# A change to a kernel

A Trainium2 kernel in Tile for eight cores. Each change is traced through the code before it is run; then its result is given, and at the end why.

## The inputs

From the reference program:

~~~python
kernel_name = 'mk_seq_postln_d1_jaxref_r8_343fdb'
_drawn_inputs = setup_float32
def setup_float32(seed: int=0):
    np.random.seed(seed)
    _w = jnp.asarray
    def _L0_attn_setup():
        import jax, jax.numpy as jnp
        import numpy as np
        NUM_HEADS = 16
        HIDDEN = 128
        HEAD_DIM = HIDDEN // NUM_HEADS
        B, L = (2, 256)
        key = jax.random.key(0)
        ks = jax.random.split(key, 5)
        scale = 1.0 / np.sqrt(HIDDEN)
        return {'x': jax.random.normal(ks[0], (B, L, HIDDEN), dtype=jnp.float32), 'Wq': jax.random.normal(ks[1], (HIDDEN, HIDDEN), dtype=jnp.float32) * scale, 'Wk': jax.random.normal(ks[2], (HIDDEN, HIDDEN), dtype=jnp.float32) * scale, 'Wv': jax.random.normal(ks[3], (HIDDEN, HIDDEN), dtype=jnp.float32) * scale, 'Wo': jax.random.normal(ks[4], (HIDDEN, HIDDEN), dtype=jnp.float32) * scale}
    _L0_attn_in = _L0_attn_setup()
    def _L0_ffn_setup():
        import jax, jax.numpy as jnp
        import numpy as np
        B, L, D = (2, 128, 128)
        HID, E, K = (256, 8, 2)
        key = jax.random.key(0)
        ks = jax.random.split(key, 4)
        std = 0.02
        return {'x': jax.random.normal(ks[0], (B, L, D), dtype=jnp.float32), 'router_scale': jnp.ones((D,), dtype=jnp.float32), 'router_w': jax.random.normal(ks[1], (D, E), dtype=jnp.float32) * std, 'gating_w': jax.random.normal(ks[2], (E, 2, HID, D), dtype=jnp.float32) * std, 'linear_w': jax.random.normal(ks[3], (E, HID, D), dtype=jnp.float32) * std, 'per_expert_scale': jnp.ones((E,), dtype=jnp.float32)}
    _L0_ffn_in = _L0_ffn_setup()
    _d = {'L0_attn_x': _L0_attn_in['x'], 'L0_attn_Wq': _L0_attn_in['Wq'], 'L0_attn_Wk': _L0_attn_in['Wk'], 'L0_attn_Wv': _L0_attn_in['Wv'], 'L0_attn_Wo': _L0_attn_in['Wo'], 'L0_ffn_router_scale': _L0_ffn_in['router_scale'], 'L0_ffn_router_w': _L0_ffn_in['router_w'], 'L0_ffn_gating_w': _L0_ffn_in['gating_w'], 'L0_ffn_linear_w': _L0_ffn_in['linear_w'], 'L0_ffn_per_expert_scale': _L0_ffn_in['per_expert_scale']}
    _x0 = _d['L0_attn_x']
    _d['L0_attn_x'] = jax.random.normal(jax.random.fold_in(jax.random.key(0), 1), (1, 2048, 128), dtype=_x0.dtype)
    del _x0
    return _d
def setup_float32(seed=0):
    import zlib
    import numpy as np
    out = dict(_drawn_inputs(seed))
    spreads = {'L0_ffn_router_scale': (1.0, 0.6), 'L0_ffn_per_expert_scale': (1.0, 0.6)}
    factors = {'L0_attn_Wq': 3.459,
     'L0_ffn_router_w': 8.0,
     'L0_ffn_gating_w': 8.0,
     'L0_ffn_linear_w': 8.0}
    for name, (base, spread) in spreads.items():
        noise = np.random.default_rng([zlib.crc32(name.encode()), seed]).standard_normal(out[name].shape)
        drawn = base * np.exp(spread * noise) if base else spread * noise
        out[name] = jnp.asarray(drawn.astype(out[name].dtype))
    for name, factor in factors.items():
        out[name] = (out[name] * factor).astype(out[name].dtype)
    return out
def setup_inputs():
    return {k: jnp.asarray(v).astype(jnp.bfloat16) for k, v in setup_float32(0).items()}
~~~

## The kernel

This version passes the check below. Lines that stand in the diff are not repeated here, as marked.

~~~python
import numpy as np
import ml_dtypes
import concourse.bass as bass
import concourse.tile as tile
from concourse import mybir
from concourse.libnrt import (
    PhysicalAddress,
    get_dma_mask_from_physical,
    logical_to_physical_core_id,
)
BF = mybir.dt.bfloat16
F32 = mybir.dt.float32
F16 = mybir.dt.float16
SCALE = 0.125
ALU = mybir.AluOpType
ACT = mybir.ActivationFunctionType
N = 8
P = 128
E = 8
def input_shard_spec():
    return {"L0_attn_x": (None, ("core_a", "core_b", "hbm"), None)}
def chip_plan(arm):
    node = arm.node_id_4 & 1
    base = arm.logical - arm.logical % N
    me = arm.logical % N
    phys = [logical_to_physical_core_id(base + r, node, trn_type="TRN2") for r in range(N)]
    assert phys[me] % 8 == arm.pa.pnc
    return me, phys
def dst_of(ap, phys, sem):
    pa = PhysicalAddress.from_phys(phys)
    return bass.Dst(ap, rid=pa.rid, pnc=pa.pnc, write_sem=sem)
def bits(mask, n, taken):
    out = 0
    for e in range(16):
        if n and (mask >> e) & 1 and not (taken >> e) & 1:
            out |= 1 << e
            n -= 1
    assert n == 0
    return out
def spread_masks(me, phys):
    taken, masks = 0, {}
    far = [r for r in range(N) if get_dma_mask_from_physical(phys[me], phys[r]) != 0xFFFF]
    for r in far + [r for r in range(N) if r not in far]:
        m = bits(get_dma_mask_from_physical(phys[me], phys[r]), 2, taken)
        taken |= m
        masks[r] = m
# ... lines 47 to 60 stand in the diff
    out = outs[0][0]
    v, s, g, pe = nc.vector, nc.scalar, nc.gpsimd, nc.tensor
# ... lines 63 to 167 stand in the diff
                masks = spread_masks(me, phys)
                tr = []
                for r in range(N):
                    m = masks[r]
                    if r > me:
                        tr.append(bass.RemoteDMATransfer(dma_engine_mask=m, srcs=[mine[:]], dsts=[dst_of(slots[:, me, :], phys[r], cc.sems[0].sem)]))
                    else:
# ... lines 175 to 319 stand in the diff
~~~

## The check

Each version is built for the chip and then run in the instruction-level simulator with its race detector on. The run must end, and the outputs must be finite and agree with the reference within bounds. A version can fail by a data race, a semaphore race, a deadlock, NaN or inf, wrong values, a read of memory that it has not written, or a refusal by the build. The simulator fills memory that was never written with NaN and refuses most reads of bytes that still belong to an earlier tile. Tile gives a tile its slot at its first write; tiles of one tag take their slots in the order in which the code first writes them, while other ready work may be reordered; a deadlock over slots is found when the kernel is built. The race detector takes semaphore waits and drains, with what follows from them, as order. Queue order serves between TensorE's matmuls and transposes, except in the row-tile case below; on another engine it does not order a compute instruction's write after an earlier compute instruction's read, whatever the distance. It also counts as data races, when nothing orders them, two engines on one PSUM bank and 32-partition quadrant, reads included; two matmuls from different row tiles of one tiling mode into one bank and quadrant; and two Pool instructions in which different Q7 cores both read or both write the same 16 partitions, the cores being counted from each operand's start partition. A wait on an engine's compute instruction covers its earlier compute instructions. Most reads of SBUF or PSUM bytes last written under another tensor's name are refused, padding included.

## Change 1, to the kernel above

~~~diff
--- before.py
+++ after.py
@@ -47,14 +47,13 @@
     return masks
 def const_table():
     i = np.arange(P)
-    ident = np.eye(P, dtype=np.float32)
-    causal = (i[:, None] <= i[None, :]).astype(np.float32)
+    causal = (i[:, None] % 64 <= np.arange(64)[None, :]).astype(np.float32)
     block = (i[:, None] // 8 == np.arange(16)[None, :]).astype(np.float32)
     block = np.repeat(block[:, :, None], 9, axis=2).reshape(P, 144)
     hm = ((i[:, None] // 8) % 4 == np.arange(4)[None, :]).astype(np.float32)
-    iota = np.tile(np.arange(8)[None, :], (P, 1)).astype(np.float32)
-    pad = np.zeros((P, 4), np.float32)
-    return np.concatenate([ident, causal, block, hm, iota, pad], axis=1).astype(ml_dtypes.bfloat16)
+    iota = np.tile(np.arange(8)[None, :], (P, 2)).astype(np.float32)
+    pad = np.zeros((P, 28), np.float32)
+    return np.concatenate([causal, block, hm, iota, pad], axis=1).astype(ml_dtypes.bfloat16)
 def kernel(tc, ins, outs):
     nc = tc.nc
     x = ins["L0_attn_x"][0]
@@ -63,105 +62,100 @@
     with (
         tc.tile_pool(name="sb", bufs=1) as sb,
         tc.tile_pool(name="wk", bufs=3) as wk,
-        tc.tile_pool(name="ps", bufs=4, space=bass.MemoryType.PSUM) as ps,
+        tc.tile_pool(name="pA", bufs=4, space=bass.MemoryType.PSUM) as pA,
+        tc.tile_pool(name="pB", bufs=2, space=bass.MemoryType.PSUM) as pB,
+        tc.tile_pool(name="pY", bufs=2, space=bass.MemoryType.PSUM) as pY,
     ):
+        def bank(name, pool=pA):
+            return pool.tile([P, 512], F32, tag="t", name=name)
+        def bankh(name, dt=BF, pool=pB):
+            return pool.tile([P, 1024], dt, tag="t", name=name)
         cst_d = nc.inline_tensor(const_table(), name="cst")
-        cst = sb.tile([P, 128 + 128 + 144 + 4 + 8 + 4], BF, name="cst")
+        cst = sb.tile([P, 256], BF, name="cst")
         xr = sb.tile([P, 2, P], BF, name="xr")
         wst = sb.tile([P, 4, P], BF, name="wst")
-        nc.sync.dma_start(out=xr[:], in_=x.rearrange("(i p) d -> p i d", p=P))
-        nc.scalar.dma_start(out=cst[:], in_=cst_d[:, :])
-        for k, nm in enumerate(["Wk", "Wv", "Wq", "Wo"]):
-            eng = nc.sync if k % 2 == 0 else nc.scalar
-            eng.dma_start(out=wst[:, k, :], in_=ins["L0_attn_" + nm][:, :])
-        ident, causal = cst[:, 0:128], cst[:, 128:256]
-        block, hmask, iota = cst[:, 256:400], cst[:, 400:404], cst[:, 404:412]
-        gw = sb.tile([P, E, 4, P], BF, name="gw")
+        gw = sb.tile([P, E, 2, 2, P], BF, name="gw")
         lw = sb.tile([P, E, 2, P], BF, name="lw")
-        gsrc = ins["L0_ffn_gating_w"][:].rearrange("e t (c p) d -> p e (t c) d", p=P)
-        lsrc = ins["L0_ffn_linear_w"][:].rearrange("e (c p) d -> p e c d", p=P)
         rw = sb.tile([P, E], BF, name="rw")
         rs = sb.tile([P, 1], BF, name="rs")
         pes = sb.tile([P, E], BF, name="pes")
+        gsrc = ins["L0_ffn_gating_w"][:].rearrange("e t (p c) d -> p (e t) (c d)", c=2)
+        lsrc = ins["L0_ffn_linear_w"][:].rearrange("e (p c) d -> p e (c d)", c=2)
+        nc.sync.dma_start(out=xr[:], in_=x.rearrange("(i p) d -> p i d", p=P))
+        nc.scalar.dma_start(out=wst[:, 0, :], in_=ins["L0_attn_Wk"][:, :])
+        nc.sync.dma_start(out=wst[:, 2, :], in_=ins["L0_attn_Wv"][:, :])
+        nc.scalar.dma_start(out=wst[:, 1, :], in_=ins["L0_attn_Wq"][:, :])
+        nc.sync.dma_start(out=cst[:], in_=cst_d[:, :])
+        nc.sync.dma_start(out=wst[:, 3, :], in_=ins["L0_attn_Wo"][:, :])
         for q in range(4):
-            nc.sync.dma_start(out=gw[:, 2 * q : 2 * q + 2], in_=gsrc[:, 2 * q : 2 * q + 2])
-        nc.sync.dma_start(out=rw[:], in_=ins["L0_ffn_router_w"][:, :])
-        nc.sync.dma_start(out=rs[:], in_=ins["L0_ffn_router_scale"][:].unsqueeze(1))
-        nc.sync.dma_start(out=pes[:], in_=ins["L0_ffn_per_expert_scale"][:].unsqueeze(0).to_broadcast([P, E]))
+            nc.sync.dma_start(
+                out=gw[:, 2 * q : 2 * q + 2].rearrange("p e t c d -> p (e t) (c d)"), in_=gsrc[:, 4 * q : 4 * q + 4]
+            )
         for q in range(2):
-            nc.sync.dma_start(out=lw[:, 4 * q : 4 * q + 4], in_=lsrc[:, 4 * q : 4 * q + 4])
+            nc.sync.dma_start(
+                out=lw[:, 4 * q : 4 * q + 4].rearrange("p e c d -> p e (c d)"), in_=lsrc[:, 4 * q : 4 * q + 4]
+            )
+        causal, block, hmask = cst[:, 0:64], cst[:, 64:208], cst[:, 208:212]
+        iota = cst[:, 212:228].rearrange("p (k e) -> p k e", k=2)
+        ident = sb.tile([P, P], BF, name="ident")
+        ident16 = sb.tile([P, P], F16, name="ident16")
         slots = sb.tile([P, N, 144], F16, name="slots")
-        every = sb.tile([P, 2, N, P], BF, name="every")
-        g.memset(slots[:], 0.0)
-        g.memset(every[:], 0.0)
+        every = sb.tile([P, 2, 4, 256], BF, name="every")
         zero = sb.tile([2, 32], F16, name="zero")
         junk = sb.tile([2, N, 32], F16, name="junk")
+        ones = sb.tile([1, P], BF, name="ones")
+        onec = sb.tile([1, 256], BF, name="onec")
+        vext = sb.tile([P, 2, 16, 9], F16, name="vext")
+        nhalf = sb.tile([P, 4], F32, name="nhalf")
+        neg1 = sb.tile([P, 1], F32, name="neg1")
+        v.memset(ident[:], 1.0)
+        v.memset(onec[:], SCALE)
+        v.memset(ones[:], 1.0)
+        v.memset(neg1[:], float(np.log(SCALE) - 1.0))
+        g.affine_select(ident[:], ident[:], [[-1, P]], ALU.is_equal, 0.0, base=0, channel_multiplier=1)
+        v.tensor_copy(ident16[:], ident[:])
+        v.memset(every[:].rearrange("p i a d -> p (i a d)").bitcast(F32), 0.0)
+        g.memset(slots[:].rearrange("p r f -> p (r f)").bitcast(F32), 0.0)
         g.memset(zero[:], 0.0)
-        ones = sb.tile([1, 256], BF, name="ones")
-        v.memset(ones[:], 1.0)
-        onec = sb.tile([1, 256], BF, name="onec")
-        v.memset(onec[:], SCALE)
-        vext = sb.tile([P, 2, 16, 9], F16, name="vext")
-        v.memset(vext[:], 1.0)
-        nhalf = sb.tile([P, 1], F32, name="nhalf")
+        g.memset(vext[:, :, :, 8:9], 1.0)
         g.memset(nhalf[:], -0.5)
-        neg1 = sb.tile([P, 1], F32, name="neg1")
-        v.memset(neg1[:], float(np.log(SCALE) - 1.0))
-        def bank(tag, name):
-            return ps.tile([P, 512], F32, tag=tag, name=name)
-        def bankb(tag, name, dt=BF):
-            return ps.tile([P, 1024], dt, tag=tag, name=name)
-        ident16 = sb.tile([P, P], F16, name="ident16")
-        v.tensor_copy(ident16[:], ident)
-        rsf = sb.tile([P, 1], F32, name="rsf")
-        v.tensor_copy(rsf[:], rs[:])
-        rwf = sb.tile([P, E], F32, name="rwf")
-        v.tensor_scalar(rwf[:], rw[:], rsf[:], None, op0=ALU.mult)
-        cen = sb.tile([P, P], F32, name="cen")
-        v.memset(cen[:], -1.0 / P)
-        v.tensor_tensor(cen[:], cen[:], ident, op=ALU.add)
-        pr = ps.tile([P, 512], F32, tag="B", name="pr")
-        pe.matmul(pr[:, 0:8], lhsT=cen[:], rhs=rwf[:], start=True, stop=True)
-        rh = sb.tile([P, 2, E], BF, name="rh")
-        v.tensor_copy(rh[:, 0, :], pr[:, 0:8])
-        v.tensor_tensor(rh[:, 1, :], pr[:, 0:8], rh[:, 0, :], op=ALU.subtract)
-        pa = ps.tile([P, 512], F32, tag="B", name="pa")
-        for k in range(2):
-            pe.matmul(pa[:, 0:8], lhsT=wst[:, 3, :], rhs=rh[:, k, :], start=(k == 0), stop=(k == 1))
-        wa = sb.tile([P, 2, E], BF, name="wa")
-        v.tensor_copy(wa[:, 0, :], pa[:, 0:8])
-        v.tensor_tensor(wa[:, 1, :], pa[:, 0:8], wa[:, 0, :], op=ALU.subtract)
+        g.dma_start(out=rw[:], in_=ins["L0_ffn_router_w"][:, :])
+        g.dma_start(out=rs[:], in_=ins["L0_ffn_router_scale"][:].unsqueeze(1))
+        g.dma_start(out=pes[:], in_=ins["L0_ffn_per_expert_scale"][:].unsqueeze(0).to_broadcast([P, E]))
         xT = sb.tile([P, 256], BF, name="xT")
-        pt = bankb("B", "pt")
-        for i in range(2):
-            pe.transpose(pt[:, i * 128 : i * 128 + 128], xr[:, i, :], ident)
+        wT = sb.tile([P, 4, P], BF, name="wT")
+        pk = bank("pk")
+        pv = bank("pv")
+        pe.matmul(pk[:, 0:256], lhsT=ones[:], rhs=onec[:], start=True, stop=False)
+        pq = bank("pq")
+        pe.matmul(pq[:, 0:256], lhsT=ones[:], rhs=onec[:], start=True, stop=False)
+        pt = bankh("pt")
+        for i in range(2):
+            pe.transpose(pt[:, i * 128 : i * 128 + 128], xr[:, i, :], ident[:])
         v.tensor_copy(xT[:], pt[:, 0:256])
-        wT = sb.tile([P, 4, P], BF, name="wT")
-        pw = bankb("B", "pw")
-        for k in range(4):
-            pe.transpose(pw[:, k * 128 : k * 128 + 128], wst[:, k, :], ident)
-        for k in range(4):
-            s.mul(wT[:, k, :], pw[:, k * 128 : k * 128 + 128], SCALE if k in (0, 2) else 1.0)
-        pkv = bank("B", "pkv")
-        for i in range(2):
-            o = pkv[:, i * 256 : i * 256 + 256]
-            pe.matmul(o, lhsT=xT[:, i * 128 : i * 128 + 128], rhs=wT[:, 0:2, :].rearrange("p k d -> p (k d)"), start=True, stop=False)
-            pe.matmul(pkv[:, i * 256 : i * 256 + 128], lhsT=ones[:, 0:128], rhs=onec[:, 0:128], start=False, stop=True)
-        pkv3 = pkv[:].rearrange("p (i c) -> p i c", i=2)
-        ek = wk.tile([P, 2, P], F32, name="ek")
-        s.activation(ek[:], pkv3[:, :, 0:128], ACT.Exp, bias=neg1[:], scale=1.0 / SCALE)
+        xTp = sb.tile([P, 2, P], BF, name="xTp")
+        pw = bankh("pw")
+        pe.transpose(pw[:, 0:128], wst[:, 0, :], ident[:])
+        s.mul(wT[:, 0, :], pw[:, 0:128], SCALE)
+        for i in range(2):
+            pe.matmul(pk[:, i * 128 : i * 128 + 128], lhsT=xT[:, i * 128 : i * 128 + 128], rhs=wT[:, 0, :], start=False, stop=(i == 1))
+        pe.transpose(pw[:, 256:384], wst[:, 2, :], ident[:])
+        v.tensor_copy(wT[:, 2, :], pw[:, 256:384])
+        ek = wk.tile([P, 256], F32, name="ek")
+        s.activation(ek[:], pk[:, 0:256], ACT.Exp, bias=neg1[:], scale=1.0 / SCALE)
         phk = sb.tile([P, 2, P], F16, name="phk")
-        v.scalar_tensor_tensor(phk[:], ek[:], SCALE, pkv3[:, :, 0:128], op0=ALU.min, op1=ALU.max)
-        for i in range(2):
-            s.copy(vext[:, i, :, 0:8], pkv3[:, i, 128:256].rearrange("p (h e) -> p h e", e=8))
-        pst = bank("B", "pst")
-        pe.matmul(pst[:, 0:144], lhsT=phk[:, 0, :], rhs=vext[:, 0].rearrange("p h e -> p (h e)"), start=True, stop=False)
-        pe.matmul(pst[:, 0:144], lhsT=phk[:, 1, :], rhs=vext[:, 1].rearrange("p h e -> p (h e)"), start=False, stop=True)
-        pe.matmul(pst[:, 144:288], lhsT=phk[:, 0, :], rhs=vext[:, 0].rearrange("p h e -> p (h e)"), start=True, stop=True)
+        v.scalar_tensor_tensor(phk[:].rearrange("p i d -> p (i d)"), ek[:], SCALE, pk[:, 0:256], op0=ALU.min, op1=ALU.max)
+        for i in range(2):
+            pe.matmul(pv[:, i * 128 : i * 128 + 128], lhsT=xT[:, i * 128 : i * 128 + 128], rhs=wT[:, 2, :], start=True, stop=True)
+        s.copy(vext[:, :, :, 0:8], pv[:, 0:256].rearrange("p (i h e) -> p i h e", i=2, e=8))
+        pe.transpose(pw[:, 128:256], wst[:, 1, :], ident[:])
+        s.mul(wT[:, 1, :], pw[:, 128:256], SCALE)
+        pst = bank("pst", pB)
+        ve = vext[:].rearrange("p i h e -> p i (h e)")
+        for i in range(2):
+            pe.matmul(pst[:, 0:144], lhsT=phk[:, i, :], rhs=ve[:, i], start=(i == 0), stop=(i == 1))
         mine = sb.tile([P, 144], F16, name="mine")
-        first = sb.tile([P, 144], F16, name="first")
         v.tensor_tensor(mine[:], pst[:, 0:144], block, op=ALU.mult)
-        v.tensor_tensor(first[:], pst[:, 144:288], block, op=ALU.mult)
         with tc.collective(replica_groups=[list(range(N))], shared_outs=[slots[:], every[:], junk[:]], sems=3) as cc:
             for arm in tc.SwitchCoreId([mybir.EngineType.Pool], n=256):
                 me, phys = chip_plan(arm)
@@ -175,145 +169,215 @@
                         tr.append(bass.RemoteDMATransfer(dma_engine_mask=m, srcs=[zero[:]], dsts=[dst_of(junk[:, me, :], phys[r], cc.sems[0].sem)]))
                 cc.remote_dma_fused(tr)
             cc.wait_inc(cc.sems[0], 16, acquire=[slots[:], junk[:]])
-            pqk = bank("B", "pqk")
-            for k, w in ((0, 2), (1, 0)):
-                o = pqk[:, k * 256 : k * 256 + 256]
-                pe.matmul(o, lhsT=wT[:, w, :], rhs=xT[:], start=True, stop=False)
-                pe.matmul(o, lhsT=ones[:, 0:128], rhs=onec[:], start=False, stop=True)
-            eqk = wk.tile([P, 512], F32, name="eqk")
-            s.activation(eqk[:], pqk[:], ACT.Exp, bias=neg1[:], scale=1.0 / SCALE)
-            qkT = sb.tile([P, 2, 256], F16, name="qkT")
-            v.scalar_tensor_tensor(qkT[:].rearrange("p k t -> p (k t)"), eqk[:], SCALE, pqk[:], op0=ALU.min, op1=ALU.max)
+            pe.matmul(pq[:, 0:256], lhsT=wT[:, 1, :], rhs=xT[:], start=False, stop=True)
+            eq = wk.tile([P, 256], F32, name="eq")
+            s.activation(eq[:], pq[:, 0:256], ACT.Exp, bias=neg1[:], scale=1.0 / SCALE)
+            qT = sb.tile([P, 256], F16, name="qT")
+            v.scalar_tensor_tensor(qT[:], eq[:], SCALE, pq[:, 0:256], op0=ALU.min, op1=ALU.max)
+            pkT = bankh("pkT", F16)
+            for i in range(2):
+                pe.transpose(pkT[:, i * 128 : i * 128 + 128], phk[:, i, :], ident16[:])
+            kT = sb.tile([P, 256], F16, name="kT")
+            s.copy(kT[:], pkT[:, 0:256])
             qx = sb.tile([P, 4, 256], F16, name="qx")
             for j in range(4):
-                v.tensor_scalar(qx[:, j, :], qkT[:, 0, :], hmask[:, j : j + 1], None, op0=ALU.mult)
-            gT = sb.tile([P, E, 4, P], BF, name="gT")
-            for e in range(E):
-                pg = bankb("B", "pg")
+                v.tensor_scalar(qx[:, j, :], qT[:], hmask[:, j : j + 1], None, op0=ALU.mult)
+            pre = sb.tile([P, 3, 144], F16, name="pre")
+            pss = bank("pss", pB)
+            for c in range(3):
+                o = pss[:, c * 144 : c * 144 + 144]
+                i, n = ((0, 64), (0, 128), (1, 64))[c]
+                pe.matmul(o, lhsT=phk[0:n, i, :], rhs=ve[0:n, i], start=True, stop=True)
+            v.tensor_tensor(
+                pre[:], pss[:, 0:432].rearrange("p (c f) -> p c f", c=3), block.unsqueeze(1).to_broadcast([P, 3, 144]), op=ALU.mult
+            )
+            pe.transpose(pw[:, 384:512], wst[:, 3, :], ident[:])
+            s.copy(wT[:, 3, :], pw[:, 384:512])
+            s.copy(xTp[:].rearrange("d i (two p) -> d i p two", two=2), xT[:].rearrange("d (i p two) -> d i p two", i=2, two=2))
+            gT = sb.tile([P, E, 2, 2, P], BF, name="gT")
+            def gate_weights(e):
+                pg = bankh("pg")
                 for c in range(4):
-                    pe.transpose(pg[:, c * 128 : c * 128 + 128], gw[:, e, c, :], ident)
-                s.copy(gT[:, e].rearrange("p c h -> p (c h)"), pg[:, 0:512])
+                    pe.transpose(pg[:, c * 128 : c * 128 + 128], gw[:, e, c // 2, c % 2, :], ident[:])
+                s.copy(gT[:, e].rearrange("p t c h -> p (t c h)"), pg[:, 0:512])
+            rh = sb.tile([P, 2, E], BF, name="rh")
+            wa = sb.tile([P, 2, E], BF, name="wa")
+            cen = sb.tile([P, P], F32, name="cen")
+            rwf = sb.tile([P, E], F32, name="rwf")
+            pesh = sb.tile([P, E], F32, name="pesh")
+            def router_weights():
+                g.tensor_scalar(cen[:], ident[:], -1.0 / P, None, op0=ALU.add)
+                g.tensor_tensor(rwf[:], rw[:], rs[:].to_broadcast([P, E]), op=ALU.mult)
+                g.tensor_scalar(pesh[:], pes[:], 0.5, None, op0=ALU.mult)
+                pr = bank("pr", pB)
+                pe.matmul(pr[:, 0:8], lhsT=cen[:], rhs=rwf[:], start=True, stop=True)
+                v.tensor_copy(rh[:, 0, :], pr[:, 0:8])
+                v.tensor_tensor(rh[:, 1, :], pr[:, 0:8], rh[:, 0, :], op=ALU.subtract)
+                for k in range(2):
+                    pe.matmul(pr[:, 16:24], lhsT=wst[:, 3, :], rhs=rh[:, k, :], start=(k == 0), stop=(k == 1))
+                v.tensor_copy(wa[:, 0, :], pr[:, 16:24])
+                v.tensor_tensor(wa[:, 1, :], pr[:, 16:24], wa[:, 0, :], op=ALU.subtract)
+            sm = sb.tile([P, 2, 16, 64], F16, name="sm")
             x1 = sb.tile([P, 2, P], F16, name="x1")
-            x1T = sb.tile([P, 256], F16, name="x1T")
-            rin = sb.tile([P, 2], F32, name="rin")
-            lg = sb.tile([P, 2, E], F32, name="lg")
-            for i in range(2):
-                sc = []
-                sm = wk.tile([P, 16, P], F16, name="sm")
-                for q in range(4):
-                    p_ = bank("A", "psc")
-                    pe.matmul(
-                        p_[:], lhsT=qkT[32 * q : 32 * q + 32, 1, i * 128 : i * 128 + 128],
-                        rhs=qx[32 * q : 32 * q + 32, :, i * 128 : i * 128 + 128],
-                        start=True, stop=True, tile_position=(32 * q, 0),
+            x1T = sb.tile([P, 2, P], F16, name="x1T")
+            x1c = sb.tile([P, 2, E, P], F16, name="x1c")
+            comb = sb.tile([P, 2, E], F16, name="comb")
+            def scores(i):
+                for b in range(2):
+                    p_ = bank("psc")
+                    for qq in range(2):
+                        for ch in range(2):
+                            q, t0 = 2 * b + qq, i * 128 + ch * 64
+                            pe.matmul(
+                                p_[64 * ch : 64 * ch + 64, qq * 256 : qq * 256 + 256],
+                                lhsT=kT[32 * q : 32 * q + 32, t0 : t0 + 64],
+                                rhs=qx[32 * q : 32 * q + 32, :, t0 : t0 + 64],
+                                start=True, stop=True, tile_position=(32 * q, 64 * ch),
+                            )
+                    v.tensor_tensor(
+                        sm[:, i, 8 * b : 8 * b + 8, :], p_[:].rearrange("p (j t) -> p j t", j=8),
+                        causal.unsqueeze(1).to_broadcast([P, 8, 64]), op=ALU.mult,
                     )
-                    v.tensor_tensor(
-                        sm[:, 4 * q : 4 * q + 4, :], p_[:].rearrange("p (j t) -> p j t", j=4),
-                        causal.unsqueeze(1).to_broadcast([P, 4, P]), op=ALU.mult,
-                    )
-                po = bank("B", "po")
-                qT = qkT[:, 0, i * 128 : i * 128 + 128]
-                n_pre = 7
-                for r in range(n_pre):
-                    pe.matmul(po[:, 0:144], lhsT=qT, rhs=slots[:, r, :], start=(r == 0), stop=False)
+            def attend(i):
+                po = bank("po", pB)
+                qt = qT[:, i * 128 : i * 128 + 128]
+                for r in range(7):
+                    pe.matmul(po[:, 0:144], lhsT=qt, rhs=slots[:, r, :], start=(r == 0), stop=False)
                 if i == 1:
-                    pe.matmul(po[:, 0:144], lhsT=qT, rhs=first[:], start=False, stop=False)
+                    pe.matmul(po[:, 0:144], lhsT=qt, rhs=pre[:, 1, :], start=False, stop=False)
+                pe.matmul(
+                    po[64:128, 0:144], lhsT=qT[:, i * 128 + 64 : i * 128 + 128], rhs=pre[:, 2 * i, :],
+                    start=False, stop=False, tile_position=(0, 64),
+                )
                 for h in range(16):
-                    pe.matmul(po[:, h * 9 : h * 9 + 9], lhsT=sm[:, h, :], rhs=vext[:, i, h, :], start=False, stop=(h == 15))
+                    for ch in range(2):
+                        a = 64 * ch
+                        pe.matmul(
+                            po[a : a + 64, h * 9 : h * 9 + 9], lhsT=sm[a : a + 64, i, h, :], rhs=vext[a : a + 64, i, h, :],
+                            start=False, stop=(h == 15 and ch == 1), tile_position=(a, a),
+                        )
                 po3 = po[:, 0:144].rearrange("p (h e) -> p h e", e=9)
                 nrm = wk.tile([P, 16], F32, name="nrm")
                 v.tensor_scalar(nrm[:].unsqueeze(2), po3[:, :, 8:9], 1e-6 * SCALE * SCALE, None, op0=ALU.max)
                 v.reciprocal(nrm[:], nrm[:])
                 o_ = wk.tile([P, P], F16, name="o_")
                 v.tensor_tensor(o_[:].rearrange("p (h e) -> p h e", e=8), po3[:, :, 0:8], nrm[:].unsqueeze(2).to_broadcast([P, 16, 8]), op=ALU.mult)
-                poT = bankb("B", "poT", F16)
+                poT = bankh("poT", F16)
                 pe.transpose(poT[:, 0:128], o_[:], ident16[:])
                 oT = wk.tile([P, P], F16, name="oT")
-                v.tensor_copy(oT[:], poT[:, 0:128])
-                ph = bank("B", "ph")
-                pe.matmul(ph[:, 0:128], lhsT=xT[:, i * 128 : i * 128 + 128], rhs=ident, start=True, stop=False)
-                pe.matmul(ph[:, 0:128], lhsT=oT[:], rhs=wT[:, 3, :], start=False, stop=True)
+                s.copy(oT[:].rearrange("d (two p) -> d p two", two=2), poT[:, 0:128].rearrange("d (p two) -> d p two", two=2))
+                ph = bank("ph", pB)
+                xp, op = xTp[:, i, :], oT[:]
+                pe.matmul(ph[:, 0:128], lhsT=xp, rhs=ident[:], start=True, stop=False)
                 for k in range(2):
-                    pe.matmul(ph[:, 128:136], lhsT=xT[:, i * 128 : i * 128 + 128], rhs=rh[:, k, :], start=(k == 0), stop=False)
+                    pe.matmul(ph[:, 128:136], lhsT=xp, rhs=rh[:, k, :], start=False, stop=False)
+                pe.matmul(ph[:, 0:128], lhsT=op, rhs=wT[:, 3, :], start=False, stop=False)
                 for k in range(2):
-                    pe.matmul(ph[:, 128:136], lhsT=oT[:], rhs=wa[:, k, :], start=False, stop=(k == 1))
+                    pe.matmul(ph[:, 128:136], lhsT=op, rhs=wa[:, k, :], start=False, stop=(k == 1))
                 st = wk.tile([P, 6], F32, name="st")
                 v.bn_stats(st[:], ph[:, 0:128])
                 mv = wk.tile([P, 2], F32, name="mv")
                 v.bn_aggr(mv[:], st[:])
-                rstd = wk.tile([P, 1], F32, name="rstd")
-                v.tensor_scalar(rstd[:], mv[:, 1:2], 1e-5, None, op0=ALU.add)
-                g.tensor_tensor(rstd[:], rstd[:], nhalf[:], op=ALU.pow)
-                v.tensor_scalar(x1[:, i, :], ph[:, 0:128], mv[:, 0:1], rstd[:], op0=ALU.subtract, op1=ALU.mult)
-                ms = wk.tile([P, 1], F32, name="ms")
-                v.tensor_scalar(ms[:], mv[:, 1:2], rstd[:], rstd[:], op0=ALU.mult, op1=ALU.mult)
-                v.tensor_scalar(ms[:], ms[:], 1e-6, None, op0=ALU.add)
-                g.tensor_tensor(ms[:], ms[:], nhalf[:], op=ALU.pow)
-                v.tensor_scalar(rin[:, i : i + 1], ms[:], rstd[:], float(P) ** -0.5, op0=ALU.mult, op1=ALU.mult)
-                v.tensor_scalar(lg[:, i, :], ph[:, 128:136], rin[:, i : i + 1], None, op0=ALU.mult)
-                px = bankb("B", "px", F16)
+                rr = wk.tile([P, 2], F32, name="rr")
+                v.tensor_scalar(rr[:, 0:1], mv[:, 1:2], 1e-5, None, op0=ALU.add)
+                v.tensor_scalar(rr[:, 1:2], mv[:, 1:2], (1.0 + 1e-6) * P, 1e-11 * P, op0=ALU.mult, op1=ALU.add)
+                g.tensor_tensor(rr[:], rr[:], nhalf[:, 0:2], op=ALU.pow)
+                v.tensor_scalar(x1[:, i, :], ph[:, 0:128], mv[:, 0:1], rr[:, 0:1], op0=ALU.subtract, op1=ALU.mult)
+                px = bankh("px", F16)
                 pe.transpose(px[:, 0:128], x1[:, i, :], ident16[:])
-                v.tensor_copy(x1T[:, i * 128 : i * 128 + 128], px[:, 0:128])
-            comb = sb.tile([P, 2, E], F32, name="comb")
-            for i in range(2):
+                s.copy(x1T[:, i, :], px[:, 0:128])
+                lg = wk.tile([P, E], F32, name="lg")
+                v.tensor_scalar(lg[:], ph[:, 128:136], rr[:, 1:2], None, op0=ALU.mult)
                 top = wk.tile([P, 8], F32, name="top")
-                v.max(top[:], lg[:, i, :])
+                v.max(top[:], lg[:])
                 ix = wk.tile([P, 8], mybir.dt.uint32, name="ix")
-                v.max_index(ix[:], top[:], lg[:, i, :])
-                ixf = wk.tile([P, 2], F32, name="ixf")
-                v.tensor_copy(ixf[:], ix[:, 0:2])
+                v.max_index(ix[:], top[:], lg[:])
                 bias = wk.tile([P, 1], F32, name="bias")
                 v.tensor_scalar(bias[:], top[:, 0:1], top[:, 1:2], -0.5, op0=ALU.add, op1=ALU.mult)
                 th = wk.tile([P, E], F32, name="th")
-                s.activation(th[:], lg[:, i, :], ACT.Tanh, bias=bias[:], scale=1.0)
-                m0 = wk.tile([P, E], F32, name="m0")
-                v.tensor_scalar(m0[:], iota, ixf[:, 0:1], 0.5, op0=ALU.is_equal, op1=ALU.mult)
-                m1 = wk.tile([P, E], F32, name="m1")
-                v.tensor_scalar(m1[:], iota, ixf[:, 1:2], 0.5, op0=ALU.is_equal, op1=ALU.mult)
-                v.tensor_tensor(m0[:], m0[:], m1[:], op=ALU.add)
-                v.tensor_tensor(m0[:], m0[:], pes[:], op=ALU.mult)
-                v.scalar_tensor_tensor(comb[:, i, :], th[:], 1.0, m0[:], op0=ALU.add, op1=ALU.mult)
-            acc = [sb.tile([P, P], F32, name=f"acc{i}") for i in range(2)]
-            for e in range(E):
-                p0 = bank("A", "p0")
-                p1 = bank("A", "p1")
-                for c in range(2):
-                    pe.matmul(p0[:, c * 256 : c * 256 + 256], lhsT=gT[:, e, c, :], rhs=x1T[:], start=True, stop=True)
-                for c in range(2):
-                    pe.matmul(p1[:, c * 256 : c * 256 + 256], lhsT=gT[:, e, 2 + c, :], rhs=x1T[:], start=True, stop=True)
-                ga = wk.tile([P, 512], BF, name="ga")
-                s.activation(ga[:], p0[:], ACT.Gelu_apprx_tanh)
+                s.activation(th[:], lg[:], ACT.Tanh, bias=bias[:], scale=1.0)
+                eq2 = wk.tile([P, 2, E], F32, name="eq2")
+                v.tensor_tensor(eq2[:], iota, ix[:, 0:2].unsqueeze(2).to_broadcast([P, 2, E]), op=ALU.is_equal)
+                m = wk.tile([P, E], F32, name="m")
+                v.tensor_tensor(m[:], eq2[:, 0, :], eq2[:, 1, :], op=ALU.add)
+                v.tensor_tensor(m[:], m[:], pesh[:], op=ALU.mult)
+                v.scalar_tensor_tensor(comb[:, i, :], th[:], 1.0, m[:], op0=ALU.add, op1=ALU.mult)
+            def combine(i):
+                for b in range(2):
+                    pc = bank("pc", pB)
+                    for k in range(4):
+                        pe.matmul(pc[:, k * 128 : k * 128 + 128], lhsT=comb[:, i, 4 * b + k : 4 * b + k + 1].to_broadcast([P, P]), rhs=ident16[:], start=True, stop=True)
+                    v.tensor_tensor(
+                        x1c[:, i, 4 * b : 4 * b + 4, :], pc[:].rearrange("p (k t) -> p k t", k=4),
+                        x1T[:, i, :].unsqueeze(1).to_broadcast([P, 4, P]), op=ALU.mult,
+                    )
+            py = [bank("py", pY) for _ in range(2)]
+            ga = sb.tile([P, 2, 4, 512], BF, name="ga")
+            def gate0(i, u):
+                p0 = bank("p0")
+                for k in range(4):
+                    pe.matmul(p0[:, k * 128 : k * 128 + 128], lhsT=gT[:, 2 * u + k // 2, 0, k % 2, :], rhs=x1T[:, i, :], start=True, stop=True)
+                s.activation(ga[:, i, u, :], p0[:], ACT.Gelu_apprx_tanh)
+            def gate1(i, u):
+                p1 = bank("p1")
+                for k in range(4):
+                    pe.matmul(p1[:, k * 128 : k * 128 + 128], lhsT=gT[:, 2 * u + k // 2, 1, k % 2, :], rhs=x1c[:, i, 2 * u + k // 2, :], start=True, stop=True)
                 at = wk.tile([P, 512], BF, name="at")
-                v.tensor_tensor(at[:], ga[:], p1[:], op=ALU.mult)
-                py = bank("B", "py")
-                for i in range(2):
-                    for c in range(2):
-                        pe.matmul(py[:, i * 128 : i * 128 + 128], lhsT=at[:, c * 256 + i * 128 : c * 256 + i * 128 + 128], rhs=lw[:, e, c, :], start=(c == 0), stop=(c == 1))
-                for i in range(2):
-                    v.scalar_tensor_tensor(
-                        acc[i][:], py[:, i * 128 : i * 128 + 128], comb[:, i, e : e + 1],
-                        x1[:, i, :] if e == 0 else acc[i][:], op0=ALU.mult, op1=ALU.add,
-                    )
+                v.tensor_tensor(at[:], ga[:, i, u, :], p1[:], op=ALU.mult)
+                if u == 0:
+                    pe.matmul(py[i][:, 0:128], lhsT=x1T[:, i, :], rhs=ident16[:], start=True, stop=False)
+                for k in range(4):
+                    pe.matmul(py[i][:, 0:128], lhsT=at[:, k * 128 : k * 128 + 128], rhs=lw[:, 2 * u + k // 2, k % 2, :], start=False, stop=(u == 3 and k == 3))
             y = sb.tile([P, 2, P], BF, name="y")
-            for i in range(2):
-                st = wk.tile([P, 6], F32, name="st2")
-                v.bn_stats(st[:], acc[i][:])
-                mv = wk.tile([P, 2], F32, name="mv2")
+            def norm2(i):
+                o = py[i][:, 0:128]
+                st = wk.tile([P, 6], F32, name="st")
+                v.bn_stats(st[:], o)
+                mv = wk.tile([P, 2], F32, name="mv")
                 v.bn_aggr(mv[:], st[:])
-                rstd = wk.tile([P, 1], F32, name="rstd2")
-                v.tensor_scalar(rstd[:], mv[:, 1:2], 1e-5, None, op0=ALU.add)
-                g.tensor_tensor(rstd[:], rstd[:], nhalf[:], op=ALU.pow)
-                v.tensor_scalar(y[:, i, :], acc[i][:], mv[:, 0:1], rstd[:], op0=ALU.subtract, op1=ALU.mult)
-            for arm in tc.SwitchCoreId([mybir.EngineType.Pool], n=256):
-                me, phys = chip_plan(arm)
-                m = get_dma_mask_from_physical(phys[me], phys[0])
-                tr = bass.RemoteDMATransfer(dma_engine_mask=m, srcs=[y[:]], dsts=[dst_of(every[:, :, me, :], phys[0], cc.sems[1].sem)], )
-                cc.remote_dma_fused([
-                    bass.RemoteDMATransfer(dma_engine_mask=m & 0x0FF0, srcs=[y[:, 0, :]], dsts=[dst_of(every[:, 0, me, :], phys[0], cc.sems[1].sem)]),
-                    bass.RemoteDMATransfer(dma_engine_mask=m & 0xF00F, srcs=[y[:, 1, :]], dsts=[dst_of(every[:, 1, me, :], phys[0], cc.sems[1].sem)]),
-                ])
-                if me == 0:
-                    total = sum(get_dma_mask_from_physical(phys[r], phys[0]).bit_count() for r in range(N))
-                    cc.wait_inc(cc.sems[1], total, acquire=[every[:]])
-        for i in range(2):
-            nc.sync.dma_start(out=out.rearrange("(r i p) d -> i p r d", r=N, i=2)[i], in_=every[:, i])
+                rr = wk.tile([P, 2], F32, name="rr")
+                v.tensor_scalar(rr[:, 0:1], mv[:, 1:2], 1e-5, None, op0=ALU.add)
+                g.tensor_tensor(rr[:, 0:1], rr[:, 0:1], nhalf[:, 0:1], op=ALU.pow)
+                v.tensor_scalar(y[:, i, :], o, mv[:, 0:1], rr[:, 0:1], op0=ALU.subtract, op1=ALU.mult)
+            def gather(i):
+                sem = cc.sems[1 + i]
+                for arm in tc.SwitchCoreId([mybir.EngineType.Pool], n=256):
+                    me, phys = chip_plan(arm)
+                    m = get_dma_mask_from_physical(phys[me], phys[0])
+                    tr = []
+                    for two, half in ((0, 0x0FF0), (1, 0xF00F)):
+                        dst = every[64 * (me % 2) : 64 * (me % 2) + 64, i, me // 2, two * 128 : two * 128 + 128]
+                        tr.append(bass.RemoteDMATransfer(dma_engine_mask=m & half, srcs=[y[64 * two : 64 * two + 64, i, :]], dsts=[dst_of(dst, phys[0], sem.sem)]))
+                    cc.remote_dma_fused(tr)
+                    if me == 0:
+                        total = sum(get_dma_mask_from_physical(phys[r], phys[0]).bit_count() for r in range(N))
+                        cc.wait_inc(sem, total, acquire=[every[:, i]])
+            def store(i):
+                dst = out.rearrange("(a b i p two) d -> b i p a (two d)", a=4, b=2, i=2, two=2)
+                for b in range(2):
+                    (nc.sync if b == 0 else nc.scalar).dma_start(out=dst[b, i], in_=every[64 * b : 64 * b + 64, i])
+            scores(0)
+            for e in range(2):
+                gate_weights(e)
+            router_weights()
+            scores(1)
+            attend(0)
+            for e in range(2, 8):
+                gate_weights(e)
+            attend(1)
+            for u in range(4):
+                gate0(0, u)
+            combine(0)
+            for u in range(4):
+                gate1(0, u)
+            for u in range(4):
+                gate0(1, u)
+            combine(1)
+            norm2(0)
+            gather(0)
+            for u in range(4):
+                gate1(1, u)
+            norm2(1)
+            gather(1)
+        for i in range(2):
+            store(i)
~~~

### Trace

1. The diff, hunk by hunk.
 - Constants: identity leaves the table, the causal mask becomes 128 by 64 on 64-row chunks, iota doubles; 64+144+4+16+28 = 256 columns.
 - Pools: `ps` becomes `pA` (4), `pB` (2), `pY` (2), each with tag `t`.
 - Loads: `gw`, `lw` are regrouped by `(p c)`, Wq and Wv swap slots of `wst`, and small loads go to Pool.
 - Setup: `ident` is made on chip, and `every` becomes `[P, 2, 4, 256]`.
 - Projections: `pk`, `pq`, `pv`, `pw`, `pst` replace `pkv`, `pqk`; `kT` comes from transposing `phk`.
 - Attention: `scores`, `attend`, `pre`, with 64-token chunks and new `tile_position` values.
 - Experts: `x1c` carries the combine weight, and `py[i]` accumulates over all experts.
 - Output: two gathers on `cc.sems[1]` and `cc.sems[2]`, then `store`.

2. PSUM space: 4 + 2 + 2 slots of one 2 KiB bank each give 8, and the Trainium skill's PSUM page gives 8 banks. A `[P, 1024]` BF or F16 tile is also 2048 bytes. The total is exactly full and legal.

3. Could the slots deadlock? In `pA` the first writes run `pk`, `pq`, `pv`; the fourth slot serves the first `psc`, and later ones take slots freed after the readers of `pk`, `pv`, `pq`. In `pB`, `pt` and `pw` fill both slots. `pst` waits for the copy of `pt` to `xT`; `pkT` waits for `mine`; `pss` waits for `kT`. `pw` is held until `s.copy(wT[:, 3, :], pw[:, 384:512])`, which needs only `wst` and `ident`, and none of its transposes needs a further slot. In `attend`, `po` frees after `o_`, `poT` after `oT`, and `ph` with `px` needs two. `pY` holds `py[0]` and `py[1]`, one slot each. No cycle.

4. Written bits. `pk` is seeded over 0:256 with `start=True`, and both projections use `start=False`, so they add. `pv` has two `start=True` matmuls in disjoint columns, each complete alone; the second clears bits, not data. In `ph`, the first matmul clears the bank's bits, so `ph[:, 128:136]` with `start=False` overwrites first and adds afterwards. In `po`, r = 0 covers all 128 rows and 144 columns, and everything later adds. In `pr`, 0:8 keeps its data when 16:24 starts. These values hold.

5. First writers. `ident` is memset before `affine_select`. `vext` column 8 is set on Pool and columns 0:8 by `s.copy`, before `pst`. `every` and `slots` are zeroed through a bitcast of the same tile. `junk` has incoming writes only. The pow operand `nhalf` is now `[P, 4]`, all memset. `pesh`, `cen`, `rwf` are written in `router_weights`, called before `attend(0)`. No unwritten read appears.

6. Index check of the attention. For i = 0, chunk 1 receives `pre[:, 0]`, the first 64 rows of block 0. For i = 1, all rows receive `pre[:, 1]`, all of block 0, and chunk 1 receives `pre[:, 2]`, the first 64 rows of block 1. That plus the in-chunk mask makes the causal prefix. Weights: `wT[:, 1, :]` is Wq with SCALE and `wT[:, 2, :]` is Wv unscaled, matching the new load slots.

7. Output layout. `xTp` and `oT` place even tokens in columns 0:64 and odd in 64:128, so y row 64·two + p is token 2p + two. Core me writes partitions 64·(me%2) onward, group me//2. `store` reads `(a b i p two)` with core 2a + b. They agree. Each semaphore expects its mask total once, and the two halves use separate semaphores from the first exchange.

8. Row tiles in `scores`. The lines are `p_ = bank("psc")` once per b, then `for qq`, `for ch`, with `q = 2 * b + qq` and `tile_position=(32 * q, 64 * ch)`. Each operand spans 32 rows and 64 output columns, so every matmul here has the same tiling mode. Trip i = 0, b = 0:
 - qq 0, ch 0: tile (0, 0), output partitions 0 to 63, columns 0:256.
 - qq 0, ch 1: tile (0, 64), partitions 64 to 127, columns 0:256.
 - qq 1, ch 0: tile (32, 0), partitions 0 to 63, columns 256:512.
 - qq 1, ch 1: tile (32, 64), partitions 64 to 127, columns 256:512.
 The columns are 256 fp32 each, so both halves lie in the one 2 KiB bank of `p_`.

9. Does anything separate the first from the third? They use row tiles 0 and 32, and both write quadrants 0 and 1 of the same bank. The only instruction between is the ch 1 matmul on the same engine; there is no wait or drain, and the vector multiply reads `p_` after all four. The Trainium skill's PSUM page states that different row tiles may not access one bank at the same time and that software must order them; it measured errors or wrong sums for same bank and quadrant. Its TensorE page describes such tiles running concurrently. The check names this case and excepts row tiles from TensorE queue order. Disjoint columns do not help, since the rule is per bank and quadrant. The removed loop allocated `psc` inside `for q`, one bank per row tile; the new one pairs q = 0 with 1, then 2 with 3. Trip b = 1 repeats it with rows 64 and 96, and i = 1 likewise.

10. The related place in `attend`: (0, 0) writes partitions 0 to 63 and (64, 64) writes 64 to 127, so row tiles of that mode land in different quadrants. The `pre` matmul at (0, 64) contracts all 128 rows, a different tiling mode from the 64-row ones. That place closes. In `pss`, every matmul starts at row 0, so no second row tile exists.

11. Legality before the run: the 32-by-64 tiles start at rows 0, 32, 64, 96 and columns 0, 64, matching operand start partitions. The stride-0 broadcast of `comb` is a stationary operand of equal dtype with `ident16`. Pool touches no PSUM operand. Nothing printed forces a refusal.

12. Weighing: the arithmetic, slots and semaphores trace as consistent. The shared bank in `scores` is met on every schedule, in the first call, before any output. The forecast is a data race reported between two score matmuls of different row tiles.

Verdict before the run: it fails with a data race (chance of passing: 6 in 100).

### Result

The version failed with a data race.

~~~text
concourse.bass_interp.WorkerRaceCondition: Worker process crashed during simulation: 1 (exit code 1), 2 (exit code 1), 3 (exit code 1), 4 (exit code 1), 5 (exit code 1), 6 (exit code 1), 7 (exit code 1), 8 (exit code 1)
Worker 1 raised bass_rust.PsumBankConflict: PSUM bank conflict (core 0): PE WRITE(psc_487) and the earlier PE WRITE(psc_487) both use PSUM bank 1, partitions 0-31, and nothing orders them: the earlier instruction is PE instruction #59 and engine PE is only synchronized with PE instructions through #48. PSUM collision: two Tensor Engine matmuls from different row tiles (stationary operands at SBUF partitions 0 and 32, tiling mode 32x64) write the same PSUM bank quadrant (partitions 0-63 and 0-63) without ordering. The PE array runs different row tiles of one tiling mode concurrently; on trn2 th [cut]
Prior Instruction I-488 :  PE Matmult wait:S[DVE_88]>=16 out=[dt.float32@psc_487_set:[[512, 64], [1, 256]]] in=[dt.float16@qx_458_set:[[1024, 32], [256, 4], [1, 64]], dt.float16@kT_456_set:[[256, 32], [1, 64]]] start_tensor_calc=True stop_tensor_calc=True tile_size=(32, 64) tile_position=(0, 0) ldweights=False  layer=timed_kernel
Current Instruction I-490 :  PE Matmult out=[dt.float32@psc_487_set+256:[[512, 64], [1, 256]]] in=[dt.float16@qx_458_set+32768:[[1024, 32], [256, 4], [1, 64]], dt.float16@kT_456_set+8192:[[256, 32], [1, 64]]] start_tensor_calc=True stop_tensor_calc=True tile_size=(32, 64) tile_position=(32, 0) ldweights=False  layer=timed_kernel
Prior Instruction Traceback:
File "kernel.py", line 359, in kernel
scores(0)
File "kernel.py", line 231, in scores
pe.matmul(
~~~

## Trying a fix

Steps 8 and 9 found this fault. PE instruction #59 (I-488, tile (0, 0)) and I-490, tile (32, 0) at `+256`, both write bank 1 of `psc_487`; PE is synchronized only through #48. The message is cut after "on trn2 th". Each q needs its own bank.

~~~diff
--- before.py
+++ after.py
@@ -224,18 +224,17 @@
             comb = sb.tile([P, 2, E], F16, name="comb")
             def scores(i):
-                for b in range(2):
+                for q in range(4):
                     p_ = bank("psc")
-                    for qq in range(2):
-                        for ch in range(2):
-                            q, t0 = 2 * b + qq, i * 128 + ch * 64
-                            pe.matmul(
-                                p_[64 * ch : 64 * ch + 64, qq * 256 : qq * 256 + 256],
-                                lhsT=kT[32 * q : 32 * q + 32, t0 : t0 + 64],
-                                rhs=qx[32 * q : 32 * q + 32, :, t0 : t0 + 64],
-                                start=True, stop=True, tile_position=(32 * q, 64 * ch),
-                            )
+                    for ch in range(2):
+                        t0 = i * 128 + ch * 64
+                        pe.matmul(
+                            p_[64 * ch : 64 * ch + 64, 0:256],
+                            lhsT=kT[32 * q : 32 * q + 32, t0 : t0 + 64],
+                            rhs=qx[32 * q : 32 * q + 32, :, t0 : t0 + 64],
+                            start=True, stop=True, tile_position=(32 * q, 64 * ch),
+                        )
                     v.tensor_tensor(
-                        sm[:, i, 8 * b : 8 * b + 8, :], p_[:].rearrange("p (j t) -> p j t", j=8),
-                        causal.unsqueeze(1).to_broadcast([P, 8, 64]), op=ALU.mult,
+                        sm[:, i, 4 * q : 4 * q + 4, :], p_[:, 0:256].rearrange("p (j t) -> p j t", j=4),
+                        causal.unsqueeze(1).to_broadcast([P, 4, 64]), op=ALU.mult,
                     )
             def attend(i):
~~~

Each `psc` bank now receives one row tile, and its two column tiles write disjoint quadrants. A slot is reused only after its vector multiply, which orders the next row tile. Heads 4q to 4q + 3 land where `attend` reads them. Four tiles per call use the four slots of `pA`, whose earlier tiles are released without `sm`, so no slot cycle appears. The remaining risk is a later fault in the experts or gathers that the early stop hid. Chance of passing: 82 in 100.

The patched version stopped with an error in the simulator.

~~~text
concourse.bass_interp.WorkerFailure: Worker process crashed during simulation: 1 (exit code 1), 2 (exit code 1), 3 (exit code 1), 4 (exit code 1), 5 (exit code 1), 6 (exit code 1), 7 (exit code 1), 8 (exit code 1)
Worker 1 raised RuntimeError: Attempt to read from psum tensor po_542 but that data is in the middle of an accumulation group.
(The other workers' errors are in this exception's `raised`, and on stderr.)
~~~

### A second try, on top of the first

The race over `psc` is gone, and a fault that it hid now shows: `po_542` is read in the middle of an accumulation group. In `attend`, the r = 0 matmul opens the group on all 128 partitions with `start=True, stop=False`. The only stop is `stop=(h == 15 and ch == 1)`, whose output is `po[64:128, 135:144]`. Partitions 0 to 63 receive their last add at h = 15, ch = 0 with `stop` false, so they are still open when `nrm` reads all rows. The removed line closed with `stop=(h == 15)` over all 128 rows, and its nine columns sufficed for the bank; the split into chunks halved the partitions closed. Each chunk's last matmul must stop its own half. The last matmuls of `pk`, `pq`, `ph` and `py` cover all partitions, and both chunks of `psc` stop.

~~~diff
--- before.py
+++ after.py
@@ -254,5 +254,5 @@
                         pe.matmul(
                             po[a : a + 64, h * 9 : h * 9 + 9], lhsT=sm[a : a + 64, i, h, :], rhs=vext[a : a + 64, i, h, :],
-                            start=False, stop=(h == 15 and ch == 1), tile_position=(a, a),
+                            start=False, stop=(h == 15), tile_position=(a, a),
                         )
                 po3 = po[:, 0:144].rearrange("p (h e) -> p h e", e=9)
~~~

At h = 15 chunk 0 closes partitions 0 to 63, then chunk 1 adds to and closes 64 to 127. No later matmul adds to `po`, and the flag leaves data and written bits as they were. The risk is that closing is tracked more widely than by quadrant, so that chunk 1 would add to a closed group; the message itself speaks against that, since a wide stop would have closed everything. Faults in the experts or gathers may still be hidden. Chance of passing: 80 in 100.

The patched version passed the check.

The first patch cures the race, and the second ends the simulator's refusal by a flag alone, with the same matmuls on the same data: the first try's run got past the `psc` race and stopped at `po`, and with `stop=(h == 15)` added the check passed in the simulator, though the patched version was not run on a chip. It gives up the packing of two values of `q` into one `psc` bank: a call writes four tiles and makes four mask multiplies instead of two. The 64-token chunks and tile positions stay. The `stop` line was not tested without the first patch.

## Why change 1 failed

The check's text and the Trainium skill's PSUM page decide the first fault: different row tiles of one tiling mode may not write one bank and quadrant unordered, whatever the columns. Before the change each `q` had its own `psc` tile. This fault is not only the simulator's: for such writes the page measured error 1004 at 4 or more fp32 columns per matmul, and here there are 256.

The second fault is one of closing a group. The runs show that the simulator refuses a read of PSUM whose accumulation group is still open, and that a stop on one half of the partitions does not close the other half. Before the change each last matmul at h = 15 wrote all 128 partitions. The PSUM page measured no effect of the last-matmul flag on hardware, so the missing stop alone would not change the sums there. This kernel on a chip is not run.

The trace in hindsight. The forecast was right about the first fault. Step 9 decided it, on the four tile positions and columns listed in step 8. Step 1 is loose in listing `pw` and `pst` among the replacements, since both already stood in the kernel.

The trace named no second fault. Step 4 followed the start flags and written bits of `po` but not its stop flags, and step 10 looked at its row tiles alone, so the open group on partitions 0 to 63 was missed. It was hidden because the first run ended in `scores(0)`.

That run settles the conflicting pair, and the build, which ended, settles that step 3's slots do not deadlock. The patched version, with four `psc` tiles a call, settles for the simulator the indices of steps 6 and 7 and the row tiles of step 10. The trace rested on no left-out line.

To carry over. When a change packs outputs of matmuls with different `tile_position` rows into one PSUM tile, check whether two row tiles of one tiling mode reach the same bank and quadrant; disjoint columns and TensorE queue order do not separate them. When it splits an accumulation by partitions, check that the last matmul of each part carries the stop, since the simulator refuses a read of a part still open.
